# A change to a kernel

A Trainium2 kernel in raw Bass. Each change is traced through the code before it is run; then its result is given, and at the end why.

## The inputs

From the reference program:

~~~python
kernel_name = 'mk_conv_seq_d2_conv_nchw512_r4_c5bf84'
~~~

The reference program's inputs, by name, type and shape:

~~~text
x: float32 [8, 128, 32, 32]
L0_conv_ln1_g: float32 [128]
L0_conv_ln1_b: float32 [128]
L0_conv_in_w: float32 [384, 128]
L0_conv_in_b: float32 [384]
L0_conv_out_w: float32 [128, 128]
L0_conv_out_b: float32 [128]
L0_conv_ln2_g: float32 [128]
L0_conv_ln2_b: float32 [128]
L0_conv_fc1_w: float32 [256, 128]
L0_conv_fc1_b: float32 [256]
L0_conv_fc2_w: float32 [128, 256]
L0_conv_fc2_b: float32 [128]
L1_conv_wq: float32 [64, 128]
L1_conv_bq: float32 [64]
L1_conv_wk: float32 [64, 128]
L1_conv_bk: float32 [64]
L1_conv_wv: float32 [64, 128]
L1_conv_bv: float32 [64]
L1_conv_wo: float32 [128, 64]
L1_conv_bo: float32 [128]
~~~

## The kernel

This version passes the check below. Parts that the changes do not touch are left out, as marked.

~~~python
from contextlib import ExitStack
import concourse.bass as bass
from concourse import mybir
F32 = mybir.dt.float32
F32R = mybir.dt.float32r
BF16 = mybir.dt.bfloat16
ACT = mybir.ActivationFunctionType
ALU = mybir.AluOpType
AXIS_X = mybir.AxisListType.X
IMAGES, C, SIDE = 8, 128, 32
WIN = 8
KEYS = WIN * WIN
TOKENS = SIDE * SIDE
HALF = TOKENS // 2
WH = HALF // KEYS
PAIRS = WH // 2
HEADS, DH = 8, 16
QUADS = 4
HIDDEN = 256
E = 64
EPS = 1e-5
SCORE_SCALE = DH ** -0.5
VB = DH + 1
Q_, K_, O_, F1_, F2_ = 0, 1, 2, 3, 5
class Loop:
    def __init__(self, eng, i):
        self.eng, self.i, self.kept = eng, i, {}
    def number(self, a, b):
        if isinstance(self.i, int):
            return a * self.i + b
        if (a, b) not in self.kept:
            self.kept[a, b] = self.eng.snap(self.i * a + b)
        return self.kept[a, b]
    def half(self, c):
        return Half(self, c)
    def image(self, c, times=1):
        return self.number(times, times * (c + 1))
    def follows(self, c):
        return not isinstance(self.i, int) or self.i + c >= 0
class Half:
    def __init__(self, loop, c):
        self.loop, self.c, self.par = loop, c, c % 2
    def n(self, back=0, times=1):
        return self.loop.number(2 * times, times * (self.c - back + 1))
    def of_parity(self, back=0, times=1):
        return self.loop.number(times, times * ((self.c - back) // 2 + 1))
    def follows(self, back):
        return not isinstance(self.loop.i, int) or 2 * self.loop.i + self.c - back >= 0
def build(nc, x, ln1_g, ln1_b, in_w, in_b, out_w, out_b, ln2_g, ln2_b, fc1_w, fc1_b, fc2_w, fc2_b,
          wq, bq, wk, bk, wv, bv, wo, bo, out):
    ctx = ExitStack()
    with ctx:
        def sb(name, shape, dt=F32):
            return ctx.enter_context(nc.sbuf_tensor(name, shape, dt))
        def sem(name):
            return ctx.enter_context(nc.semaphore(name))
        def sems(name, n):
            return [sem(f"{name}{k}") for k in range(n)]
# ... lines 59 to 114 left out
        hid = sb("hid", [128, 2, HALF])
        hid_h = sb("hid_h", [128, 2, HALF], F32R)
        hid_l = sb("hid_l", [128, 2, HALF], F32R)
        y2 = sb("y2", [C, HALF])
        y2_h = sb("y2_h", [C, 2, HALF], F32R)
        y2_l = sb("y2_l", [C, 2, HALF], F32R)
# ... lines 121 to 124 left out
        m_h = sb("m_h", [C, C], F32R)
        m_l = sb("m_l", [C, C], F32R)
        d_col = sb("d_col", [C, 1])
        out_sb = sb("out_sb", [C, 2, HALF])
        def bank(name, dt=F32):
            return ctx.enter_context(nc.psum_tensor(name, [128, 512], dt))
# ... lines 131 to 133 left out
        p_a = [bank("p_a0"), bank("p_a1")]
        p_c = [bank("p_c0"), bank("p_c1")]
        p_d = bank("p_d")
# ... lines 137 to 140 left out
        ob_kept, w_scaled, w_high, w_ready = sem("ob_kept"), sem("w_scaled"), sem("w_high"), sem("w_ready")
# ... lines 142 to 145 left out
        xnT_ready, xn_high, xn_low, xn_full = sem("xnT_ready"), sem("xn_high"), sem("xn_low"), sem("xn_full")
        q_ready, q_high, q_low, k_ready, k_high, k_low = (
            sem("q_ready"), sem("q_high"), sem("q_low"), sem("k_ready"), sem("k_high"), sem("k_low"))
        v_ready, v_kept = sem("v_ready"), sem("v_kept")
# ... lines 150 to 159 left out
        fc1_ready, hid_high, hid_full, hid_low = sems("fc1_ready", 2), sems("hid_high", 2), sems("hid_full", 2), sems("hid_low", 2)
        fc2_ready, y2_ready, y2_high, y2_low = sem("fc2_ready"), sem("y2_ready"), sem("y2_high"), sem("y2_low")
# ... lines 162 to 164 left out
        fin_ready, fin_kept = sems("fin_ready", 2), sems("fin_kept", 2)
        out_dma = sems("out_dma", 2)
        exp_table, silu_table = sem("exp_table"), sem("silu_table")
        pool_waits, pe_waits, dve_waits = sem("pool_waits"), sem("pe_waits"), sem("dve_waits")
        QKV_W_LOADS, W_LOADS = 4, 16
        def col(k, n=1, rows=128):
            return cols[0:rows, k:k + n]
        def in_windows(half, v):
            return half.rearrange("p (v win row c) -> p v win row c", v=2, win=4, row=WIN)[:, v]
        def in_rows(half, v):
            return half.rearrange("p (v row win c) -> p v win row c", v=2, row=WIN, win=4)[:, v]
        def images(eng, prologue, step_even, step_odd, epilogue):
            prologue(Loop(eng, 0))
            first, last = Loop(eng, 0), Loop(eng, IMAGES - 1)
            step_even(first, more=True, c=False)
            step_odd(first, more=True, d=False)
            with eng.Fori(1, IMAGES - 1) as i:
                body = Loop(eng, i)
                step_even(body, more=True, c=True)
                step_odd(body, more=True, d=True)
            step_even(last, more=False, c=True)
            step_odd(last, more=False, d=True)
            epilogue(last)
        block = ctx.enter_context(nc.Block())
        @block.sync
        def _(sp):
            def load(dst, src, done=w_dma):
                sp.dma_start(dst, src).then_inc(done, 16)
            def column(v, n=1):
                return v.rearrange("(n p) -> p n", n=n)
            x_rows = x.rearrange("b c (h row) win -> b h c (row win)", h=2)
            def load_x(h):
                src = x_rows[h.loop.number(1, h.c // 2), h.par]
                if h.follows(2):
                    sp.wait_ge(xT_ready, h.n(2))
                if h.follows(2):
                    sp.wait_ge(x_res_set, h.n(2))
                sp.dma_start(x_in[:, h.par, :], src).then_inc(x_dma[h.par], 16)
# ... lines 203 to 224 left out
            def spread_q(h):
                sp.wait_ge(q_high, h.n())
                if h.follows(2):
                    sp.wait_ge(scoreT_ready[PAIRS - 1], h.n(2))
                for j in range(QUADS):
                    head_pair = slice(32 * j, 32 * j + 32)
                    sp.dma_start(qd_h[head_pair, h.par, j, :].bitcast(F32), q_h[head_pair, :].bitcast(F32)).then_inc(q_high_dma, 16)
                sp.wait_ge(q_low, h.n())
                for j in range(QUADS):
                    head_pair = slice(32 * j, 32 * j + 32)
                    sp.dma_start(qd_l[head_pair, h.par, j, :].bitcast(F32), q_l[head_pair, :].bitcast(F32)).then_inc(q_low_dma, 16)
            def spread_v(h):
                sp.wait_ge(v_kept, h.n())
                if h.follows(2):
                    sp.wait_ge(attn_ready[PAIRS - 1], h.n(2))
                slot = vd[:, h.par].rearrange("row (p win) a d j -> row p win a (d j)", win=2)
                for a in range(2):
                    for win in range(2):
                        sp.dma_start(slot[64 * a:64 * a + 64, :, win, a, 0:KEYS],
                                     v_tok[64 * win:64 * win + 64, :, 64 * a:64 * a + 64]).then_inc(v_dma, 16)
            def store(loop, c):
                for half in range(2):
                    dst = out.rearrange("b c (h row) win -> b h c (row win)", h=2)[loop.number(1, c), half]
                    sp.wait_ge(fin_kept[half], loop.image(c))
                    sp.dma_start(dst, out_sb[:, half, :]).then_inc(out_dma[half], 16)
            def prologue(loop):
                sp.wait_ge(q_zero_set[0], 2)
                spread_q(loop.half(0))
                sp.wait_ge(v_const_set, 5)
                spread_v(loop.half(0))
                sp.wait_ge(q_zero_set[1], 2)
            def step_even(loop, more, c):
                if more:
                    load_x(loop.half(2))
                spread_q(loop.half(1))
                spread_v(loop.half(1))
            def step_odd(loop, more, d):
                if more:
                    load_x(loop.half(3))
                    spread_q(loop.half(2))
                    spread_v(loop.half(2))
                if d:
                    store(loop, -1)
            def epilogue(loop):
                store(loop, 0)
                for half in range(2):
                    sp.wait_ge(out_dma[half], 16 * IMAGES)
            images(sp, prologue, step_even, step_odd, epilogue)
        @block.gpsimd
        def _(pool):
# ... lines 275 to 278 left out
            pool.wait_ge(ident_set, 2)
            pool.tensor_scalar(neg_ident[:], ident[:], -1.0, None, ALU.mult).then_inc(const_ready, 1)
            pool.memset(minus_half[:], -0.5).then_inc(const_ready, 1)
            pool.memset(vd[:], 0.0).then_inc(v_const_set, 1)
# ... lines 283 to 287 left out
            def waited():
                pool.sem_inc(pool_waits, 1)
            def residual(h):
                pool.wait_ge(x_dma[h.par], h.of_parity(times=16))
                if h.follows(2):
                    pool.wait_ge(y1_ready, h.n(2))
                waited()
                for v in range(2):
                    last = pool.tensor_scalar(in_windows(x_res[:, h.par, :], v), in_rows(x_in[:, h.par, :], v),
                                              out_b2[:, 0:1], None, ALU.add)
                last.then_inc(x_res_set, 1)
            def rstd(h, mv, mv_set, var_set, out_, out_set, read):
                pool.wait_ge(mv_set, h.n())
                if h.follows(1):
                    pool.wait_ge(read, h.n(1))
                waited()
                pool.tensor_scalar(out_[:], mv[:, :, 1], EPS, None, ALU.add).then_inc(var_set, 1)
                pool.wait_ge(var_set, h.n())
                pool.tensor_tensor(out_[:], out_[:], minus_half[:], ALU.pow).then_inc(out_set, 1)
            def hidden_low(h, t):
                pool.wait_ge(hid_high[t], h.n())
                pool.wait_ge(hid_full[t], h.n())
                if h.follows(1):
                    pool.wait_ge(fc2_ready, h.n(1))
                pool.tensor_tensor(hid_l[:, t], hid[:, t], hid_h[:, t].bitcast(F32), ALU.subtract).then_inc(hid_low[t], 1)
            def y2_low_part(h):
                pool.wait_ge(y2_high, h.n())
                pool.tensor_tensor(y2_l[:, h.par], y2[:], y2_h[:, h.par].bitcast(F32), ALU.subtract).then_inc(y2_low, 1)
            def rstd1_of(h):
                rstd(h, mv1, ln1_mv, ln1_var, rstd1, ln1_rstd, xn_tok_set)
            def rstd2_of(h):
                rstd(h, mv2, ln2_mv, ln2_var, rstd2, ln2_rstd, yn_tok_set)
            def prologue(loop):
                rstd1_of(loop.half(0))
                pool.memset(qd_h[:, 1].bitcast(F32), 0.0).then_inc(q_zero_set[1], 1)
                pool.memset(qd_l[:, 1].bitcast(F32), 0.0).then_inc(q_zero_set[1], 1)
                rstd1_of(loop.half(1))
                pool.wait_ge(ob_kept, 1)
                residual(loop.half(0))
            def step(loop, b, with_a, with_next, with_c, with_tail):
                a, next_a, c, tail = loop.half(b.c + 1), loop.half(b.c + 2), loop.half(b.c - 1), loop.half(b.c - 2)
                if with_tail:
                    y2_low_part(tail)
                if with_c:
                    rstd2_of(c)
                if with_a:
                    residual(a)
                if with_next:
                    rstd1_of(next_a)
                if with_c:
                    hidden_low(c, 0)
                    hidden_low(c, 1)
            def step_even(loop, more, c):
                step(loop, loop.half(0), True, more, c, c)
            def step_odd(loop, more, d):
                step(loop, loop.half(1), more, more, True, d)
            def epilogue(loop):
                c = loop.half(1)
                y2_low_part(loop.half(0))
                rstd2_of(c)
                hidden_low(c, 0)
                hidden_low(c, 1)
                y2_low_part(c)
            images(pool, prologue, step_even, step_odd, epilogue)
        @block.tensor
        def _(pe):
            def three_passes(dst, blocks, moving):
                passes = [(weight, moving_part) for (b_h, b_l), (m_h, m_l) in zip(blocks, moving)
                          for weight, moving_part in ((b_h, m_h), (b_h, m_l), (b_l, m_h))]
                for k, (weight, moving_part) in enumerate(passes):
                    last = pe.matmul(dst, weight, moving_part, start=k == 0, stop=k == len(passes) - 1)
                return last
            def weights(b):
                return wh[:, b, :], wl[:, b, :]
            def load_qkv_weights():
                pe.wait_ge(qkv_w_dma, 16 * QKV_W_LOADS)
                for k in range(3):
                    last = pe.transpose(p_score[:, C * k:C * k + C], in_w_rows[:, k, :], ident[:])
                last.then_inc(wT_ready, 1)
                pe.wait_ge(wT_kept, 1)
                for k in range(3):
                    last = pe.matmul(p_d[:, k:k + 1], wT[:, k, :], col(B1), start=True, stop=True)
                last.then_inc(bias_ready, 1)
            def load_weights():
                pe.wait_ge(w_dma, 16 * W_LOADS)
                blocks = [out_w_rows[:]] + [fc1_rows[:, k, :] for k in range(2)] + \
                         [fc2_rows[:, 0:C], fc2_rows[:, C:2 * C]] + [kv_rows[:]]
                for k, weight in enumerate(blocks):
                    pe.transpose(p_c[k // 4][:, C * (k % 4):C * (k % 4) + C], weight, ident[:])
                pe.transpose(p_c[1][0:E, 2 * C:3 * C], wo_rows[:], ident[:]).then_inc(wT_ready, 1)
            def load_biases():
                pe.wait_ge(wT_kept, 2)
                pe.wait_ge(bias_kept, 1)
                for k in range(2):
                    pe.matmul(p_d[:, 3 + k:4 + k], wT[:, 4 + k, :], col(B2), start=True, stop=True)
                pe.matmul(p_d[:, 8:9], wT[:, 3, :], qkv_b[:, 2:3], start=True, stop=True).then_inc(bias_ready, 1)
            def a_transpose(h):
                pe.wait_ge(x_dma[h.par], h.of_parity(times=16))
                if h.follows(1):
                    pe.wait_ge(v_kept, h.n(1))
                for t in range(4):
                    last = pe.transpose(p_a[0][:, C * t:C * t + C], x_in[:, h.par, C * t:C * t + C], ident[:])
                last.then_inc(xT_ready, 1)
            def a_back(h):
                pe.wait_ge(xn_tok_set, h.n())
                if h.follows(1):
                    pe.wait_ge(k_high, h.n(1))
                if h.follows(1):
                    pe.wait_ge(k_low, h.n(1))
                for t in range(4):
                    last = pe.transpose(p_a[1][:, C * t:C * t + C], xn_tok[:, t, :], ident[:])
                last.then_inc(xnT_ready, 1)
            def a_q(h):
                pe.wait_ge(xn_high, h.n())
                pe.wait_ge(xn_low, h.n())
                three_passes(p_a[0][:], [weights(Q_)], [(xn_h[:], xn_l[:])]).then_inc(q_ready, 1)
            def a_k(h):
                pe.wait_ge(xn_full, h.n())
                three_passes(p_a[1][:], [weights(K_)], [(xn_h[:], xn_l[:])]).then_inc(k_ready, 1)
            def a_v(h):
                pe.wait_ge(q_high, h.n())
                pe.wait_ge(q_low, h.n())
                for p in range(PAIRS):
                    last = pe.matmul(p_a[0][:, C * p:C * p + C], xn[:, C * p:C * p + C], wv_cols[:],
                                     start=True, stop=True)
                last.then_inc(v_ready, 1)
            def b_score(h, p):
                if p == 0:
                    pe.wait_ge(q_high_dma, h.n(times=16 * QUADS))
                    pe.wait_ge(kd_high[0], h.n())
                    pe.wait_ge(kd_high[1], h.n())
# ... lines 419 to 428 left out
            def b_scoreT(h, p):
                pe.wait_ge(max_wide_ready[p], h.n())
                if p == 0:
                    pe.wait_ge(q_low_dma, h.n(times=16 * QUADS))
                    pe.wait_ge(kd_ready, h.n())
                    if h.follows(1):
                        pe.wait_ge(probs_ready[PAIRS - 1], h.n(1))
                else:
                    pe.wait_ge(probs_ready[p - 1], h.n())
                dst = p_scoreT[:].rearrange("row (win j q) -> row win j q", win=2, j=QUADS)
                for j in range(QUADS):
                    pe.matmul(dst[:, :, j, :], max_wide[:, p % 2, 2 * j:2 * j + 2, :],
                              neg_ident[:], start=j == 0, stop=False, skip_group_check=True)
                for win in range(2):
                    window = 2 * p + win
                    for k, (kd, qd) in enumerate(((kd_h, qd_h), (kd_h, qd_l), (kd_l, qd_h))):
                        last = pe.matmul(dst[:, win], kd[:, h.par, window], qd[:, h.par, :, KEYS * window:KEYS * (window + 1)],
                                         start=False, stop=win == 1 and k == 2, skip_group_check=True)
                last.then_inc(scoreT_ready[p], 1)
            def b_attn(h, p):
                pe.wait_ge(probs_ready[p], h.n())
                if p == 0:
                    pe.wait_ge(v_dma, h.n(times=16 * 4))
                    if h.follows(1):
                        pe.wait_ge(o_tok_ready[PAIRS - 1], h.n(1))
                else:
                    pe.wait_ge(o_tok_ready[p - 1], h.n())
                for win in range(2):
                    for j in range(QUADS):
                        last = pe.matmul(p_attn[64 * win:64 * win + 64, 2 * VB * j:2 * VB * (j + 1)],
                                         probs[:, p % 2, win, j, :],
                                         vd[:, h.par, 2 * p + win, :, :, j].rearrange("row a d -> row (a d)"),
                                         start=True, stop=True)
                last.then_inc(attn_ready[p], 1)
            def c_transpose(h):
                pe.wait_ge(o_tok_ready[PAIRS - 1], h.n())
                if h.follows(1):
                    pe.wait_ge(hid_high[0], h.n(1))
                if h.follows(1):
                    pe.wait_ge(hid_full[0], h.n(1))
                for p in range(PAIRS):
                    last = pe.transpose(p_c[0][:, C * p:C * p + C], o_tok[:, p, :], ident[:])
                last.then_inc(oT_ready, 1)
            def c_project(h):
                pe.wait_ge(o_high, h.n())
                pe.wait_ge(o_low, h.n())
                three_passes(p_c[0][:], [weights(O_)], [(o_h[:], o_l[:])]).then_inc(proj_ready, 1)
            def c_yT(h):
                pe.wait_ge(y1_ready, h.n())
                for t in range(4):
                    last = pe.transpose(p_c[0][:, C * t:C * t + C], y1[:, h.par, C * t:C * t + C], ident[:])
                last.then_inc(yT_ready, 1)
            def c_back(h):
                pe.wait_ge(yn_tok_set, h.n())
                for t in range(4):
                    last = pe.transpose(p_c[0][:, C * t:C * t + C], yn_tok[:, t, :], ident[:])
                last.then_inc(ynT_ready, 1)
            def c_fc1(h, t):
                pe.wait_ge(yn_high, h.n())
                pe.wait_ge(yn_low, h.n())
                if t == 1:
                    if h.follows(1):
                        pe.wait_ge(kv_kept, h.n(1))
                three_passes(p_c[t][:], [weights(F1_ + t)], [(yn_h[:], yn_l[:])]).then_inc(fc1_ready[t], 1)
            def c_fc2(h):
                pe.wait_ge(hid_high[0], h.n())
                pe.wait_ge(hid_low[0], h.n())
                pe.wait_ge(hid_high[1], h.n())
                pe.wait_ge(hid_low[1], h.n())
                three_passes(p_c[1][:], [weights(F2_), weights(F2_ + 1)],
                             [(hid_h[:, t], hid_l[:, t]) for t in range(2)]).then_inc(fc2_ready, 1)
            def c_kv(h):
                pe.wait_ge(y2_ready, h.n())
                for t in range(4):
                    last = pe.matmul(p_c[1][:, C * t:C * t + C], y2[:, C * t:C * t + C], wT[:, 8, :],
                                     start=True, stop=True)
                last.then_inc(kv_ready, 1)
            def d_kvT(loop, c):
                pe.wait_ge(kv_kept, loop.number(2, 2 * c + 2))
                if loop.follows(c - 1):
                    pe.wait_ge(fin_kept[1], loop.image(c - 1))
                for n in range(8):
                    tile = kv_tok[:, n // 4, n % 4]
                    last = pe.matmul(p_d[0:E, 0:E], tile[:, E:2 * E], tile[:, 0:E], start=n == 0, stop=n == 7)
                last.then_inc(kvT_ready, 1)
            def d_bT(loop, c):
                pe.wait_ge(kvT_kept, loop.image(c))
                pe.sem_inc(pe_waits, 1)
                pe.matmul(p_d[0:E, 0:C], kvT[:], wT[0:E, 9, :], start=True, stop=True).then_inc(bT_ready, 1)
            def d_mT(loop, c):
                pe.wait_ge(bT_kept, loop.image(c))
                pe.matmul(p_d[:, 0:C], wq_rows[:], bT[:], start=True, stop=True)
                pe.matmul(p_d[:, C:C + 1], bT[:], col(BQ, rows=E), start=True, stop=True).then_inc(mT_ready, 1)
            def d_final(loop, c, half):
                if half == 0:
                    pe.wait_ge(m_high, loop.image(c))
                    pe.wait_ge(m_low, loop.image(c))
                    pe.wait_ge(d_kept, loop.image(c))
                    pe.wait_ge(y2_low, loop.number(2, 2 * c + 2))
                else:
                    pe.wait_ge(fin_kept[0], loop.image(c))
                three_passes(p_d[:], [(m_h[:], m_l[:])], [(y2_h[:, half], y2_l[:, half])]).then_inc(fin_ready[half], 1)
            def prologue(loop):
                a = loop.half(0)
                pe.wait_ge(ident_set, 2)
                a_transpose(a)
                load_qkv_weights()
                a_back(a)
                pe.wait_ge(w_ready, 1)
                a_q(a)
                a_k(a)
                a_v(a)
                load_weights()
                a_transpose(loop.half(1))
                load_biases()
                pe.wait_ge(const_ready, 4)
            def step(loop, b, with_a, with_next, with_c, with_tail, with_d):
                a, next_a, c, tail = loop.half(b.c + 1), loop.half(b.c + 2), loop.half(b.c - 1), loop.half(b.c - 2)
                b_score(b, 0)
                if with_c:
                    c_transpose(c)
                if with_a:
                    a_back(a)
                b_score(b, 1)
                b_scoreT(b, 0)
                if with_c:
                    c_project(c)
                b_score(b, 2)
                if with_tail:
                    c_fc2(tail)
                b_attn(b, 0)
                if with_c:
                    c_yT(c)
                if with_a:
                    a_q(a)
                if with_tail:
                    c_kv(tail)
                b_scoreT(b, 1)
                b_score(b, 3)
                if with_d:
                    d_kvT(loop, -1)
                if with_a:
                    a_k(a)
                b_attn(b, 1)
                if with_a:
                    a_v(a)
                if with_d:
                    d_bT(loop, -1)
                b_scoreT(b, 2)
                if with_d:
                    d_mT(loop, -1)
                if with_next:
                    a_transpose(next_a)
                if with_c:
                    c_back(c)
                b_attn(b, 2)
                if with_d:
                    d_final(loop, -1, 0)
                b_scoreT(b, 3)
                if with_c:
                    c_fc1(c, 0)
                    c_fc1(c, 1)
                if with_d:
                    d_final(loop, -1, 1)
                b_attn(b, 3)
            def step_even(loop, more, c):
                step(loop, loop.half(0), True, more, c, c, False)
                if not c:
                    pe.wait_ge(w_ready, 2)
            def step_odd(loop, more, d):
                step(loop, loop.half(1), more, more, True, d, d)
            def epilogue(loop):
                c = loop.half(1)
                c_fc2(loop.half(0))
                c_transpose(c)
                c_kv(loop.half(0))
                c_project(c)
                c_yT(c)
                c_back(c)
                c_fc1(c, 0)
                c_fc1(c, 1)
                c_fc2(c)
                c_kv(c)
                d_kvT(loop, 0)
                d_bT(loop, 0)
                d_mT(loop, 0)
                d_final(loop, 0, 0)
                d_final(loop, 0, 1)
            images(pe, prologue, step_even, step_odd, epilogue)
        @block.scalar
        def _(act):
            def load_exp_table(h):
                if h.follows(1):
                    act.wait_ge(exp_table, h.n(1))
                act.activation(table_sink[:, 0:1], ident[:, 0:1], ACT.Exp).then_inc(exp_table, 1)
            def load_silu_table(h):
                if h.follows(1):
                    act.wait_ge(silu_table, h.n(1))
                act.activation(table_sink[:, 1:2], ident[:, 0:1], ACT.Silu).then_inc(silu_table, 1)
            def a_xn(h):
                act.wait_ge(xnT_ready, h.n())
                if h.follows(1):
                    act.wait_ge(q_ready, h.n(1))
                if h.follows(1):
                    act.wait_ge(v_ready, h.n(1))
                for dst, done in ((xn_h, xn_high), (xn, xn_full)):
                    for v in range(2):
                        last = act.activation(in_windows(dst[:], v), in_rows(p_a[1][:], v), ACT.Copy)
                    last.then_inc(done, 1)
            def a_q(h):
                act.wait_ge(q_ready, h.n())
                if h.follows(1):
                    act.wait_ge(q_high_dma, h.n(1, times=16 * QUADS))
                act.activation(q_h[:], p_a[0][:], ACT.Identity, bias=qkv_b[:, 0:1]).then_inc(q_high, 1)
            def a_k(h):
                act.wait_ge(k_ready, h.n())
                if h.follows(1):
                    act.wait_ge(kd_high[0], h.n(1))
                if h.follows(1):
                    act.wait_ge(kd_high[1], h.n(1))
                act.activation(k_h[:], p_a[1][:], ACT.Identity, bias=qkv_b[:, 1:2]).then_inc(k_high, 1)
            def a_k_block(h, a):
                if h.follows(2):
                    act.wait_ge(scoreT_ready[PAIRS - 1], h.n(2))
                act.wait_ge(k_high, h.n())
                act.activation(kd_h[:, h.par, :, a, :], k_h[:].bitcast(F32).rearrange("p (win k) -> p win k", k=KEYS),
                               ACT.Copy, scale=head_a[:, a:a + 1]).then_inc(kd_high[a], 1)
            def a_v(h):
                act.wait_ge(v_ready, h.n())
                if h.follows(1):
                    act.wait_ge(v_dma, h.n(1, times=16 * 4))
                act.activation(v_tok[:], p_a[0][:], ACT.Copy).then_inc(v_kept, 1)
            def b_exp(h, p):
                act.wait_ge(scoreT_ready[p], h.n())
                if p < 2:
                    if h.follows(1):
                        act.wait_ge(attn_ready[p + 2], h.n(1))
                else:
                    act.wait_ge(attn_ready[p - 2], h.n())
                act.activation(probs[:, p % 2], p_scoreT[:].rearrange("row (win j q) -> row win j q", win=2, j=QUADS),
                               ACT.Exp, scale=SCORE_SCALE).then_inc(probs_ready[p], 1)
            def b_widen(h, p):
                act.wait_ge(max_ready[p], h.n())
                act.wait_ge(scoreT_ready[p - 2], h.n())
                act.activation(max_wide[:, p % 2], row_max[:, p % 2].unsqueeze(2).to_broadcast([128, HEADS, KEYS]),
                               ACT.Copy).then_inc(max_wide_ready[p], 1)
            def c_y2(h):
                act.wait_ge(y2_ready, h.n())
                if h.follows(2):
                    act.wait_ge(fin_ready[h.par], h.of_parity(2))
                act.activation(y2_h[:, h.par], y2[:], ACT.Copy).then_inc(y2_high, 1)
            def c_o(h):
                act.wait_ge(oT_ready, h.n())
                if h.follows(1):
                    act.wait_ge(proj_ready, h.n(1))
                act.activation(o_h[:], p_c[0][:], ACT.Copy).then_inc(o_high, 1)
            def c_yn(h):
                act.wait_ge(ynT_ready, h.n())
                if h.follows(1):
                    act.wait_ge(fc1_ready[1], h.n(1))
                act.activation(yn_h[:], p_c[0][:], ACT.Copy).then_inc(yn_high, 1)
            def c_silu(h, t):
                act.wait_ge(fc1_ready[t], h.n())
                if h.follows(1):
                    act.wait_ge(fc2_ready, h.n(1))
                if h.follows(1):
                    act.wait_ge(hid_low[t], h.n(1))
                act.activation(hid_h[:, t], p_c[t][:], ACT.Silu, bias=fc1_b2[:, t:t + 1]).then_inc(hid_high[t], 1)
                act.activation(hid[:, t], p_c[t][:], ACT.Silu, bias=fc1_b2[:, t:t + 1]).then_inc(hid_full[t], 1)
            def d_out(loop, c, half):
                act.wait_ge(fin_ready[half], loop.image(c))
                if loop.follows(c - 1):
                    act.wait_ge(out_dma[half], loop.image(c - 1, times=16))
                for v in range(2):
                    last = act.activation(in_rows(out_sb[:, half, :], v), in_windows(p_d[:], v), ACT.Identity,
                                          bias=d_col[:, 0:1])
                last.then_inc(fin_kept[half], 1)
            def prologue(loop):
                a = loop.half(0)
                act.wait_ge(ident_set, 2)
                act.activation(table_sink[:, 2:3], ident[:, 0:1], ACT.Exp)
                act.wait_ge(const_ready, 4)
                act.wait_ge(bias_kept, 1)
                a_xn(a)
                a_q(a)
                a_k(a)
                a_k_block(a, 0)
                a_k_block(a, 1)
                a_v(a)
            def step(loop, b, with_a, with_next, with_c, with_tail, with_d):
                a, next_a, c, tail = loop.half(b.c + 1), loop.half(b.c + 2), loop.half(b.c - 1), loop.half(b.c - 2)
                if with_c:
                    c_o(c)
                load_exp_table(b)
                if with_a:
                    a_xn(a)
                b_exp(b, 0)
                b_widen(b, 2)
                if with_tail:
                    c_y2(tail)
                if with_a:
                    a_q(a)
                b_exp(b, 1)
                if with_a:
                    a_k(a)
                    a_k_block(a, 0)
                    a_v(a)
                    a_k_block(a, 1)
                b_exp(b, 2)
                b_widen(b, 3)
                if with_c:
                    c_yn(c)
                if with_d:
                    d_out(loop, -1, 0)
                b_exp(b, 3)
                load_silu_table(b)
                if with_c:
                    c_silu(c, 0)
                    c_silu(c, 1)
                if with_d:
                    d_out(loop, -1, 1)
            def step_even(loop, more, c):
                step(loop, loop.half(0), True, more, c, c, False)
            def step_odd(loop, more, d):
                step(loop, loop.half(1), more, more, True, d, d)
            def epilogue(loop):
                c = loop.half(1)
                c_y2(loop.half(0))
                c_o(c)
                c_yn(c)
                c_silu(c, 0)
                c_silu(c, 1)
                c_y2(c)
                d_out(loop, 0, 0)
                d_out(loop, 0, 1)
            images(act, prologue, step_even, step_odd, epilogue)
        @block.vector
        def _(dve):
            dve.memset(qd_h[:, 0].bitcast(F32), 0.0).then_inc(q_zero_set[0], 1)
            dve.memset(qd_l[:, 0].bitcast(F32), 0.0).then_inc(q_zero_set[0], 1)
            dve.wait_ge(ident_set, 2)
            heads = ident[:].rearrange("p (j a d) -> p a j d", j=QUADS, a=2)
            for a in range(2):
                dve.tensor_reduce(head_a[:, a:a + 1], heads[:, a], mybir.AxisListType.XY, ALU.add).then_inc(const_ready, 1)
            def load_qkv_weights():
                dve.wait_ge(wT_ready, 1)
                dve.tensor_copy(wT[:, 0:3, :], p_score[:, 0:3 * C]).then_inc(wT_kept, 1)
                dve.wait_ge(wT_kept, 1)
                dve.tensor_scalar(w_full[:, Q_:K_ + 1, :], wT[:, 0:2, :], col(G1), None, ALU.mult)
                dve.tensor_scalar(wv_cols[:].rearrange("p (a d j) -> p a d j", a=2, d=DH),
                                  wT[:, 2, :].rearrange("p (j a d) -> p a d j", j=QUADS, a=2), col(G1), None, ALU.mult
                                  ).then_inc(w_scaled, 1)
                dve.wait_ge(w_scaled, 1)
                dve.tensor_copy(wh[:, 0:2], w_full[:, 0:2]).then_inc(w_high, 1)
                dve.wait_ge(w_high, 1)
                dve.tensor_tensor(wl[:, 0:2], w_full[:, 0:2], wh[:, 0:2].bitcast(F32), ALU.subtract).then_inc(w_ready, 1)
                dve.wait_ge(bias_ready, 1)
                dve.tensor_tensor(qkv_b[:], p_d[:, 0:3], col(INB, 3), ALU.add).then_inc(bias_kept, 1)
            def load_weights():
                dve.wait_ge(wT_ready, 2)
                dve.tensor_copy(wT[:, 3:7, :], p_c[0][:])
                dve.tensor_copy(wT[0:E, 9, :], p_c[1][0:E, 2 * C:3 * C])
                dve.tensor_copy(wT[:, 7:9, :], p_c[1][:, 0:2 * C]).then_inc(wT_kept, 1)
            def load_biases():
                dve.wait_ge(bias_ready, 2)
                dve.tensor_tensor(fc1_b2[:], p_d[:, 3:5], col(FC1B, 2), ALU.add)
                dve.tensor_tensor(out_b2[:], p_d[:, 8:9], col(OUTB), ALU.add).then_inc(ob_kept, 1)
            def split_weights():
                dve.wait_ge(wT_kept, 2)
                dve.tensor_copy(w_full[:, O_, :], wT[:, 3, :])
                dve.tensor_scalar(w_full[:, F1_:F1_ + 2, :], wT[:, 4:6, :], col(G2), None, ALU.mult)
                dve.tensor_copy(w_full[:, F2_:F2_ + 2, :], wT[:, 6:8, :]).then_inc(w_scaled, 1)
                dve.wait_ge(w_scaled, 2)
                dve.tensor_copy(wh[:, 2:7], w_full[:, 2:7]).then_inc(w_high, 1)
                dve.wait_ge(w_high, 2)
                dve.tensor_tensor(wl[:, 2:7], w_full[:, 2:7], wh[:, 2:7].bitcast(F32), ALU.subtract).then_inc(w_ready, 1)
            def statistics(h, src, ready, stats, stats_set, mv, mv_set, read):
                dve.wait_ge(ready, h.n())
# ... lines 807 to 811 left out
                dve.wait_ge(stats_set, h.n())
                dve.sem_inc(dve_waits, 1)
                for t in range(4):
                    last = dve.bn_aggr(mv[:, t, :], stats[:, t, :])
                last.then_inc(mv_set, 1)
            def normalise(h, dst, src, mv, rstd, rstd_set, done, read):
                dve.wait_ge(rstd_set, h.n())
                if h.follows(1):
                    dve.wait_ge(read, h.n(1))
                for t in range(4):
                    last = dve.tensor_scalar(dst[:, t, :], src[:, C * t:C * t + C], mv[:, t, 0:1], rstd[:, t:t + 1],
                                             ALU.subtract, ALU.mult)
                last.then_inc(done, 1)
            def a_stats(h):
                statistics(h, p_a[0], xT_ready, stats1, ln1_stats, mv1, ln1_mv, xn_tok_set)
            def a_norm(h):
                normalise(h, xn_tok, p_a[0], mv1, rstd1, ln1_rstd, xn_tok_set, xnT_ready)
            def a_xn(h):
                dve.wait_ge(xn_full, h.n())
                if h.follows(1):
                    dve.wait_ge(k_ready, h.n(1))
                for v in range(2):
                    last = dve.tensor_tensor(in_windows(xn_l[:], v), in_rows(p_a[1][:], v),
                                             in_windows(xn_h[:].bitcast(F32), v), ALU.subtract)
                last.then_inc(xn_low, 1)
            def a_q(h):
                dve.wait_ge(q_high, h.n())
                if h.follows(1):
                    dve.wait_ge(q_low_dma, h.n(1, times=16 * QUADS))
                dve.scalar_tensor_tensor(q_l[:], p_a[0][:], qkv_b[:, 0:1], q_h[:].bitcast(F32),
                                         ALU.add, ALU.subtract).then_inc(q_low, 1)
            def a_k(h):
                dve.wait_ge(k_high, h.n())
                if h.follows(1):
                    dve.wait_ge(kd_ready, h.n(1))
                dve.scalar_tensor_tensor(k_l[:], p_a[1][:], qkv_b[:, 1:2], k_h[:].bitcast(F32),
                                         ALU.add, ALU.subtract).then_inc(k_low, 1)
            def a_k_low_blocks(h):
                if h.follows(2):
                    dve.wait_ge(scoreT_ready[PAIRS - 1], h.n(2))
                dve.wait_ge(k_low, h.n())
                for a in range(2):
                    last = dve.tensor_scalar(kd_l[:, h.par, :, a, :],
                                             k_l[:].bitcast(F32).rearrange("p (win k) -> p win k", k=KEYS),
                                             head_a[:, a:a + 1], None, ALU.mult)
                last.then_inc(kd_ready, 1)
            def b_max(h, p):
                dve.wait_ge(score_ready[p], h.n())
                if p < 2:
                    if h.follows(1):
                        dve.wait_ge(max_wide_ready[p + 2], h.n(1))
                else:
                    dve.wait_ge(max_wide_ready[p - 2], h.n())
                dve.tensor_reduce(row_max[:, p % 2], p_score[:].rearrange("row (h k) -> row h k", h=HEADS), AXIS_X, ALU.max
                                  ).then_inc(max_ready[p], 1)
            def b_widen_first(h, p):
                dve.wait_ge(max_ready[p], h.n())
                if h.follows(1):
                    dve.wait_ge(scoreT_ready[p + 2], h.n(1))
                dve.tensor_copy(max_wide[:, p], row_max[:, p].unsqueeze(2).to_broadcast([128, HEADS, KEYS])
                                ).then_inc(max_wide_ready[p], 1)
            def b_norm(h, p):
                dve.wait_ge(attn_ready[p], h.n())
                if p == 0:
                    if h.follows(1):
                        dve.wait_ge(oT_ready, h.n(1))
                heads = p_attn[:, 0:HEADS * VB].rearrange("row (h d) -> row h d", h=HEADS)
                dve.reciprocal(inv_sum[:], heads[:, :, DH]).then_inc(inv_ready[p], 1)
                dve.wait_ge(inv_ready[p], h.n())
                dve.tensor_tensor(o_tok[:, p, :].rearrange("row (h d) -> row h d", h=HEADS), heads[:, :, 0:DH],
                                  inv_sum[:].unsqueeze(2).to_broadcast([128, HEADS, DH]), ALU.mult
                                  ).then_inc(o_tok_ready[p], 1)
            def c_o(h):
                dve.wait_ge(o_high, h.n())
                if h.follows(1):
                    dve.wait_ge(proj_ready, h.n(1))
                dve.tensor_tensor(o_l[:], p_c[0][:], o_h[:].bitcast(F32), ALU.subtract).then_inc(o_low, 1)
            def c_y1(h):
                dve.wait_ge(proj_ready, h.n())
                dve.wait_ge(x_res_set, h.n())
                if h.follows(2):
                    dve.wait_ge(y2_ready, h.n(2))
                dve.tensor_tensor(y1[:, h.par], p_c[0][:], x_res[:, h.par, :], ALU.add).then_inc(y1_ready, 1)
            def c_stats(h):
                statistics(h, p_c[0], yT_ready, stats2, ln2_stats, mv2, ln2_mv, yn_tok_set)
            def c_norm(h):
                normalise(h, yn_tok, p_c[0], mv2, rstd2, ln2_rstd, yn_tok_set, ynT_ready)
            def c_yn(h):
                dve.wait_ge(yn_high, h.n())
                dve.tensor_tensor(yn_l[:], p_c[0][:], yn_h[:].bitcast(F32), ALU.subtract).then_inc(yn_low, 1)
            def c_y2(h):
                dve.wait_ge(fc2_ready, h.n())
                if h.follows(1):
                    dve.wait_ge(y2_low, h.n(1))
                dve.wait_ge(y1_ready, h.n())
                dve.scalar_tensor_tensor(y2[:], p_c[1][:], col(FC2B), y1[:, h.par], ALU.add, ALU.add).then_inc(y2_ready, 1)
            def c_kv(h):
                dve.wait_ge(kv_ready, h.n())
                if h.follows(2):
                    dve.wait_ge(kvT_ready, h.of_parity(2))
                dve.tensor_tensor(kv_tok[:, h.par], p_c[1][:].rearrange("row (t e) -> row t e", t=4),
                                  kv_bias[:].unsqueeze(1).to_broadcast([128, 4, 2 * E]), ALU.add).then_inc(kv_kept, 1)
            def d_kvT(loop, c):
                dve.wait_ge(kvT_ready, loop.image(c))
                dve.tensor_scalar(kvT[:], p_d[0:E, 0:E], 1.0 / TOKENS, None, ALU.mult).then_inc(kvT_kept, 1)
            def d_bT(loop, c):
                dve.wait_ge(bT_ready, loop.image(c))
                dve.tensor_copy(bT[:], p_d[0:E, 0:C]).then_inc(bT_kept, 1)
            def d_mT(loop, c):
                dve.wait_ge(mT_ready, loop.image(c))
                if loop.follows(c - 1):
                    dve.wait_ge(fin_ready[1], loop.image(c - 1))
                if loop.follows(c - 1):
                    dve.wait_ge(fin_kept[1], loop.image(c - 1))
                dve.tensor_tensor(mT[:], p_d[:, 0:C], ident[:], ALU.add).then_inc(mT_kept, 1)
                dve.tensor_tensor(d_col[:], p_d[:, C:C + 1], col(BO), ALU.add).then_inc(d_kept, 1)
                dve.wait_ge(mT_kept, loop.image(c))
                dve.tensor_copy(m_h[:], mT[:]).then_inc(m_high, 1)
                dve.wait_ge(m_high, loop.image(c))
                dve.tensor_tensor(m_l[:], mT[:], m_h[:].bitcast(F32), ALU.subtract).then_inc(m_low, 1)
            def prologue(loop):
                a = loop.half(0)
                a_stats(a)
                load_qkv_weights()
                a_norm(a)
                a_xn(a)
                a_q(a)
                a_k(a)
                a_k_low_blocks(a)
                load_weights()
                a_stats(loop.half(1))
                load_biases()
                a_norm(loop.half(1))
            def step(loop, b, with_a, with_next, with_c, with_tail, with_d):
                a, next_a, c, tail = loop.half(b.c + 1), loop.half(b.c + 2), loop.half(b.c - 1), loop.half(b.c - 2)
                b_max(b, 0)
                b_widen_first(b, 0)
                if with_c:
                    c_o(c)
                b_max(b, 1)
                b_widen_first(b, 1)
                if with_c:
                    c_y1(c)
                b_max(b, 2)
                if with_a:
                    a_xn(a)
                if with_tail:
                    c_y2(tail)
                b_norm(b, 0)
                if with_c:
                    c_stats(c)
                if with_a:
                    a_q(a)
                if with_tail:
                    c_kv(tail)
                b_max(b, 3)
                if with_d:
                    d_kvT(loop, -1)
                if with_a:
                    a_k(a)
                if with_c:
                    c_norm(c)
                if with_d:
                    d_bT(loop, -1)
                b_norm(b, 1)
                if with_d:
                    d_mT(loop, -1)
                if with_next:
                    a_stats(next_a)
                if with_c:
                    c_yn(c)
                b_norm(b, 2)
                if with_a:
                    a_k_low_blocks(a)
                if with_next:
                    a_norm(next_a)
                b_norm(b, 3)
            def step_even(loop, more, c):
                step(loop, loop.half(0), True, more, c, c, False)
                if not c:
                    split_weights()
            def step_odd(loop, more, d):
                step(loop, loop.half(1), more, more, True, d, d)
            def epilogue(loop):
                c = loop.half(1)
                c_y2(loop.half(0))
                c_o(c)
                c_kv(loop.half(0))
                c_y1(c)
                c_stats(c)
                c_norm(c)
                c_yn(c)
                c_y2(c)
                c_kv(c)
                d_kvT(loop, 0)
                d_bT(loop, 0)
                d_mT(loop, 0)
            images(dve, prologue, step_even, step_odd, epilogue)
_INS = ['x', 'L0_conv_ln1_g', 'L0_conv_ln1_b', 'L0_conv_in_w', 'L0_conv_in_b', 'L0_conv_out_w', 'L0_conv_out_b',
        'L0_conv_ln2_g', 'L0_conv_ln2_b', 'L0_conv_fc1_w', 'L0_conv_fc1_b', 'L0_conv_fc2_w', 'L0_conv_fc2_b',
        'L1_conv_wq', 'L1_conv_bq', 'L1_conv_wk', 'L1_conv_bk', 'L1_conv_wv', 'L1_conv_bv', 'L1_conv_wo', 'L1_conv_bo']
def kernel(**inputs):
    import numpy as np
    import concourse.bacc as bacc
    from concourse.bass_utils import run_bass_kernel_spmd
    nc = bacc.Bacc("TRN2", target_bir_lowering=False, num_devices=1)
    arrays, args = {}, []
    for name in _INS:
        a = np.ascontiguousarray(inputs[name])
        arrays[f"in_{name}"] = a
        args.append(nc.dram_tensor(f"in_{name}", a.shape, mybir.dt.from_np(a.dtype), kind="ExternalInput").ap())
    args.append(nc.dram_tensor("out", (IMAGES, C, SIDE, SIDE), F32, kind="ExternalOutput").ap())
    build(nc, *args)
    result = run_bass_kernel_spmd(nc, [arrays], core_ids=[0])
    return result.results[0]["out"]
~~~

## The check

Each version is built for the chip and then run in the instruction-level simulator with its race detector on. The run must end, and the outputs must be finite and agree with the reference within bounds. A version can fail by a data race, a semaphore race, a deadlock, NaN or inf, wrong values, a read of memory that it has not written, or a refusal by the build. The simulator fills memory that was never written with NaN and refuses most reads of bytes that still belong to an earlier tile.

## Change 1, to the kernel above

~~~diff
--- before.py
+++ after.py
@@ -343,10 +343,8 @@
                 step(loop, loop.half(1), more, more, True, d)
             def epilogue(loop):
                 c = loop.half(1)
+                rstd2_of(c)
                 y2_low_part(loop.half(0))
-                rstd2_of(c)
-                hidden_low(c, 0)
-                hidden_low(c, 1)
                 y2_low_part(c)
             images(pool, prologue, step_even, step_odd, epilogue)
         @block.tensor
@@ -472,6 +470,7 @@
             def c_project(h):
                 pe.wait_ge(o_high, h.n())
                 pe.wait_ge(o_low, h.n())
+                pe.wait_ge(w_ready, 2)
                 three_passes(p_c[0][:], [weights(O_)], [(o_h[:], o_l[:])]).then_inc(proj_ready, 1)
             def c_yT(h):
                 pe.wait_ge(y1_ready, h.n())
@@ -519,15 +518,15 @@
                 pe.wait_ge(bT_kept, loop.image(c))
                 pe.matmul(p_d[:, 0:C], wq_rows[:], bT[:], start=True, stop=True)
                 pe.matmul(p_d[:, C:C + 1], bT[:], col(BQ, rows=E), start=True, stop=True).then_inc(mT_ready, 1)
-            def d_final(loop, c, half):
+            def d_final(loop, c, half, dst):
                 if half == 0:
                     pe.wait_ge(m_high, loop.image(c))
                     pe.wait_ge(m_low, loop.image(c))
                     pe.wait_ge(d_kept, loop.image(c))
                     pe.wait_ge(y2_low, loop.number(2, 2 * c + 2))
-                else:
+                elif dst is p_d:
                     pe.wait_ge(fin_kept[0], loop.image(c))
-                three_passes(p_d[:], [(m_h[:], m_l[:])], [(y2_h[:, half], y2_l[:, half])]).then_inc(fin_ready[half], 1)
+                three_passes(dst[:], [(m_h[:], m_l[:])], [(y2_h[:, half], y2_l[:, half])]).then_inc(fin_ready[half], 1)
             def prologue(loop):
                 a = loop.half(0)
                 pe.wait_ge(ident_set, 2)
@@ -583,27 +582,25 @@
                     c_back(c)
                 b_attn(b, 2)
                 if with_d:
-                    d_final(loop, -1, 0)
+                    d_final(loop, -1, 0, p_d)
                 b_scoreT(b, 3)
                 if with_c:
                     c_fc1(c, 0)
                     c_fc1(c, 1)
                 if with_d:
-                    d_final(loop, -1, 1)
+                    d_final(loop, -1, 1, p_d)
                 b_attn(b, 3)
             def step_even(loop, more, c):
                 step(loop, loop.half(0), True, more, c, c, False)
-                if not c:
-                    pe.wait_ge(w_ready, 2)
             def step_odd(loop, more, d):
                 step(loop, loop.half(1), more, more, True, d, d)
             def epilogue(loop):
                 c = loop.half(1)
+                c_transpose(c)
+                c_project(c)
                 c_fc2(loop.half(0))
-                c_transpose(c)
+                c_yT(c)
                 c_kv(loop.half(0))
-                c_project(c)
-                c_yT(c)
                 c_back(c)
                 c_fc1(c, 0)
                 c_fc1(c, 1)
@@ -612,8 +609,9 @@
                 d_kvT(loop, 0)
                 d_bT(loop, 0)
                 d_mT(loop, 0)
-                d_final(loop, 0, 0)
-                d_final(loop, 0, 1)
+                d_final(loop, 0, 0, p_d)
+                pe.wait_ge(v_kept, 2 * IMAGES)
+                d_final(loop, 0, 1, p_a[0])
             images(pe, prologue, step_even, step_odd, epilogue)
         @block.scalar
         def _(act):
@@ -753,14 +751,13 @@
                 step(loop, loop.half(1), more, more, True, d, d)
             def epilogue(loop):
                 c = loop.half(1)
+                c_o(c)
                 c_y2(loop.half(0))
-                c_o(c)
                 c_yn(c)
                 c_silu(c, 0)
                 c_silu(c, 1)
                 c_y2(c)
                 d_out(loop, 0, 0)
-                d_out(loop, 0, 1)
             images(act, prologue, step_even, step_odd, epilogue)
         @block.vector
         def _(dve):
@@ -827,7 +824,7 @@
             def a_norm(h):
                 normalise(h, xn_tok, p_a[0], mv1, rstd1, ln1_rstd, xn_tok_set, xnT_ready)
             def a_xn(h):
-                dve.wait_ge(xn_full, h.n())
+                dve.wait_ge(xn_high, h.n())
                 if h.follows(1):
                     dve.wait_ge(k_ready, h.n(1))
                 for v in range(2):
@@ -929,6 +926,18 @@
                 dve.tensor_copy(m_h[:], mT[:]).then_inc(m_high, 1)
                 dve.wait_ge(m_high, loop.image(c))
                 dve.tensor_tensor(m_l[:], mT[:], m_h[:].bitcast(F32), ALU.subtract).then_inc(m_low, 1)
+            def hidden_low(h, t):
+                dve.wait_ge(hid_high[t], h.n())
+                dve.wait_ge(hid_full[t], h.n())
+                dve.wait_ge(fc2_ready, h.n(1))
+                dve.tensor_tensor(hid_l[:, t], hid[:, t], hid_h[:, t].bitcast(F32), ALU.subtract).then_inc(hid_low[t], 1)
+            def d_out_last(loop):
+                dve.wait_ge(fin_ready[1], loop.image(0))
+                dve.wait_ge(out_dma[1], loop.image(-1, times=16))
+                for v in range(2):
+                    last = dve.tensor_scalar(in_rows(out_sb[:, 1, :], v), in_windows(p_a[0][:], v), d_col[:, 0:1],
+                                             None, ALU.add)
+                last.then_inc(fin_kept[1], 1)
             def prologue(loop):
                 a = loop.half(0)
                 a_stats(a)
@@ -938,8 +947,8 @@
                 a_q(a)
                 a_k(a)
                 a_k_low_blocks(a)
+                a_stats(loop.half(1))
                 load_weights()
-                a_stats(loop.half(1))
                 load_biases()
                 a_norm(loop.half(1))
             def step(loop, b, with_a, with_next, with_c, with_tail, with_d):
@@ -958,6 +967,8 @@
                 if with_tail:
                     c_y2(tail)
                 b_norm(b, 0)
+                if not with_c:
+                    split_weights()
                 if with_c:
                     c_stats(c)
                 if with_a:
@@ -988,24 +999,25 @@
                 b_norm(b, 3)
             def step_even(loop, more, c):
                 step(loop, loop.half(0), True, more, c, c, False)
-                if not c:
-                    split_weights()
             def step_odd(loop, more, d):
                 step(loop, loop.half(1), more, more, True, d, d)
             def epilogue(loop):
                 c = loop.half(1)
+                c_o(c)
+                c_y1(c)
                 c_y2(loop.half(0))
-                c_o(c)
+                c_stats(c)
                 c_kv(loop.half(0))
-                c_y1(c)
-                c_stats(c)
                 c_norm(c)
                 c_yn(c)
+                hidden_low(c, 0)
+                hidden_low(c, 1)
                 c_y2(c)
                 c_kv(c)
                 d_kvT(loop, 0)
                 d_bT(loop, 0)
                 d_mT(loop, 0)
+                d_out_last(loop)
             images(dve, prologue, step_even, step_odd, epilogue)
 _INS = ['x', 'L0_conv_ln1_g', 'L0_conv_ln1_b', 'L0_conv_in_w', 'L0_conv_in_b', 'L0_conv_out_w', 'L0_conv_out_b',
         'L0_conv_ln2_g', 'L0_conv_ln2_b', 'L0_conv_fc1_w', 'L0_conv_fc1_b', 'L0_conv_fc2_w', 'L0_conv_fc2_b',
~~~

### Trace

1. The diff in order:
 - Pool epilogue: `rstd2_of(c)` goes first and `hidden_low` leaves for DVE (hid_l, hid_low).
 - PE `c_project`: gains `pe.wait_ge(w_ready, 2)`, and the wait after the first `step_even` goes.
 - PE `d_final`: takes `dst`; the last half goes to p_a[0] behind `v_kept` 16.
 - PE epilogue: reordered (p_c banks).
 - ACT epilogue: `c_o` goes first and the last `d_out` is dropped.
 - DVE `a_xn`: waits on `xn_high` instead of `xn_full` (bank p_a[1], xn_l).
 - DVE: new `hidden_low` and `d_out_last`.
 - DVE prologue: `a_stats(half(1))` precedes `load_weights`.
 - DVE `split_weights`: moves into the first step.
 - DVE epilogue: reordered.

2. Pool epilogue: can it block? `rstd2_of(c)` needs ln2_mv from DVE `c_stats(c)`. DVE reaches that after `c_o`, `c_y1` and `c_y2(half 0)`. `c_y2(half 0)` wants y2_low of half -1, which Pool did in the last `step_odd` as `tail`. `c_y1(c)` wants y2_ready two halves back, which is also half -1 and done. y2_low of half 0 is needed only by `c_y2(c)`, later on. No cycle arises here.

3. PE epilogue run against the others.
 - `c_transpose(c)` waits o_tok_ready and the previous hid_high[0] and hid_full[0], so p_c[0] is free.
 - `c_project` needs o_high (ACT `c_o`, now first) and o_low (DVE `c_o`, first).
 - `c_fc2(half 0)` writes p_c[1] after hid_high[1] and hid_low[1]. The latter follows hid_full[1], so both silu reads are over.
 - `c_yT(c)` needs y1_ready, given by DVE `c_y1` before `c_y2(half 0)`.
 - `c_kv(half 0)` needs y2_ready, and `c_stats` is fed by the earlier `c_yT`.
 - `c_fc1(c, 1)` waits kv_kept of half 0, which DVE gives before `c_norm`.
 Every wait has a producer earlier in this interleaving.

4. DVE `hidden_low`: are the hid_low increments from two engines ordered? Counts 1..15 come from Pool and 16 from DVE. DVE first waits `fc2_ready, h.n(1)` = 15. PE raised that after waiting hid_low 15 on both t. The sixteenth increment is therefore after all Pool ones, and the hid_l overwrite is after PE's read. hid_high and hid_full at 16 cover the two inputs.

5. w_ready: who reads wh[2:7] before the value 2? The first `step_even` has no c or tail, so only slots 0 and 1 are used. The first `step_odd` meets `c_project` before `c_fc1` or `c_fc2`, and it waits for 2. DVE raises 2 in the first step, the only call with `with_c` false. Inside `split_weights` the waits (wT_kept 2, w_scaled 2, w_high 2) are all raised by DVE itself earlier. In the loop, 2 is a constant already reached. This closes.

6. DVE prologue order: `a_stats(half 1)` needs xT_ready 2. PE's `load_weights` waits only w_dma, and `a_transpose(half 1)` waits x_dma and v_kept 1 from ACT, neither of which needs wT_kept 2. `load_biases` on PE waits wT_kept 2, which DVE gives after the stats. The inner lines of `statistics` are left out, but the visible order has no cycle.

7. The final half in p_a[0]: who last used that bank? The last `a_norm` read is ordered by xn_tok_set in `a_back`, the DVE `a_q` read by q_low in PE `a_v`, and the ACT `a_v` read by v_kept. Halves number 16, so v_kept 16 is the last. y2_low 2*7+2 = 16 covers y2 half 1. `dst is p_d` is false, so fin_kept[0] is skipped, which suits a different bank from p_d.

8. `d_out_last`:
 - fin_ready[1] reaches 8; out_dma[1] 16*7 = 112 frees out_sb[:, 1].
 - d_col was written by DVE itself; PE waited d_kept 8 before the matmuls behind fin_ready[1], so the read is ordered.
 - fin_kept[1] gets seven from ACT and the eighth from DVE. `d_mT(loop, 0)` waited for 7 beforehand, which orders the two.
 - Views are [128, 4, 8, 8] on both sides, as in `a_xn`; a PSUM fp32 source and SBUF output are legal for DVE.
 SP's store of image 7 waits fin_kept[1] 8. This closes.

9. DVE `a_xn`: what did `xn_full` order? ACT runs `for dst, done in ((xn_h, xn_high), (xn, xn_full))`: two copies from p_a[1] into xn_h, with xn_high on the second, then two more copies from p_a[1] into xn, then xn_full. DVE formerly read p_a[1] after all four. Now it waits `dve.wait_ge(xn_high, h.n())` and reads `in_rows(p_a[1][:], v)`.

 Data first: xn_h is complete at xn_high, xn_l is not touched by ACT, and both engines only read p_a[1]. There is no hazard on values. PE `a_k` writes p_a[1] after xn_full, and after xn_low through the earlier `a_q`, so neither read is overwritten.

10. Does the bank allow the two reads? p_a[1] is one 2 KiB bank over 128 partitions, so ACT and DVE use the same bank in all four quadrants. The Trainium skill's page on PSUM says that any two different engines on one bank and quadrant collide, a ScalarE read with a VectorE read included. It says the hardware does not arbitrate and that reads can return wrong data.

 First trip, prologue half 0: ACT copies v=0 and v=1 to xn_h and xn_high becomes 1. ACT then starts the xn copies with no further wait. DVE has finished `a_norm(half 0)`, its `follows(1)` wait is off, and xn_high 1 is its only gate. Both streams therefore start together, each 2 × 256 elements per partition. A middle trip has the same lack of order; k_ready of the previous half says nothing about ACT's present copies.

11. Does any line elsewhere order them? xn_full is waited on only by PE `a_k`, which comes after `a_q` and so after xn_low. ACT waits for nothing from DVE between its two pairs. The pair is unordered in both directions, for all 16 halves. The other two-engine reads here stay ordered, for example: DVE `a_q` waits q_high, `c_o` waits o_high, and `c_yn` waits yn_high, each following ACT's only read of that bank.

12. Weighing: the reorderings, the handed-over semaphores and the p_a[0] output close. The first fault met is the simultaneous ACT and DVE read of bank p_a[1] in the prologue, which nothing separates. The remaining doubt is whether the detector counts two reads as a PSUM bank conflict; the values themselves would otherwise agree. The forecast is a bank conflict reported as a data race.

Verdict before the run: it fails with a data race (chance of passing: 27 in 100).

### Result

The version failed with a data race.

~~~text
PsumBankConflict: PSUM bank conflict (core 0): DVE READ(p_a1) and the earlier Activation READ(p_a1) both use PSUM bank 4, partitions 0-31, and nothing orders them: the earlier instruction is Activation instruction #5 and engine DVE is only synchronized with Activation instructions through #3.
Prior Instruction I-1808 : ACT Activation out=[dt.float32@xn_set+256:[[512, 128], [1, 256]]] in=[dt.float32@p_a1_set+256:[[512, 128], [8, 4], [32, 8], [1, 8]], 0, 1, 0] func=ActivationFunctionType.Copy  update:S[xn_full]++1
Current Instruction I-2252 : DVE TensorTensor wait:S[xn_high]>=1 out=[dt.float32r@xn_l_set:[[512, 128], [1, 256]]] in=[dt.float32@p_a1_set:[[512, 128], [8, 4], [32, 8], [1, 8]], dt.float32@xn_h_set:[[512, 128], [1, 256]]] op=AluOpType.subtract 
~~~

## Trying a fix

Steps 10 and 11 found this fault: I-1808 is the `v=1` copy that raises `xn_full`, and I-2252 waits only for `xn_high` 1, which leaves Activation #5 unordered on bank 4. A repair must put DVE `a_xn` behind `xn_full`, as only the changed wait is at fault.

~~~diff
--- before.py
+++ after.py
@@ -825,5 +825,5 @@
                 normalise(h, xn_tok, p_a[0], mv1, rstd1, ln1_rstd, xn_tok_set, xnT_ready)
             def a_xn(h):
-                dve.wait_ge(xn_high, h.n())
+                dve.wait_ge(xn_full, h.n())
                 if h.follows(1):
                     dve.wait_ge(k_ready, h.n(1))
~~~

ACT raises `xn_full` after all four copies out of `p_a[1]`, so the DVE reads follow both pairs and `xn_h` is complete too. ACT needs nothing from this DVE step to get there, so no cycle arises. The remaining risk is a fault hidden behind the first: the `hid_low` and `fin_kept[1]` handovers, `p_a[0]` for the last half, or the reordered epilogues. Their counts close on the printed lines, and only the left-out lines stay in doubt. Chance of passing: 88 in 100.

The patched version passed the check.

The run confirms that with DVE `a_xn` back on `xn_full` the check passes; the patched version was not run on a chip. The patch cures the fault with a real order behind all four ScalarE reads. It gives up the overlap of the VectorE subtract with the two `xn` copies, which is one line of the change. The try's "A repair must put DVE `a_xn` behind `xn_full`" says too much. Another place, untested, is ScalarE's loop: copying `xn` first would put `xn_high` last, and the changed wait could stay.

## Why change 1 failed

The rule comes from the Trainium skill's PSUM page: two engines may not use one bank and quadrant at the same time, reads included; the check reports such a pair when nothing orders the two. Before the change, the wait on `xn_full` protected these lines, since ScalarE raises it on the last of its four `a_xn` reads of that bank; its later read in `a_k` waits for `k_ready`, which follows `xn_low`.

On a chip (not run) the page says such reads raise `PSUM_COLLISION` and mostly return wrong data when they overlap, so harm is possible there too.

The trace in hindsight. The forecast before the first run was right. Steps 9 and 10 decided it: step 9 found that `xn_high` precedes two more ScalarE reads of p_a[1], and step 10 applied the read-against-read bank rule. Both findings hold, but step 9's "There is no hazard on values" is true only of the order of writes and reads: by the page that step 10 cites, colliding reads can return wrong data. Step 11's "ACT's only read of that bank" is true only of the data then in the bank. ScalarE's `a_v` reads p_a[0] again and its `c_silu(c, 0)` reads p_c[0] again, but PE's refill waits for `q_low` or `yn_low` first, so those reads are ordered too. Step 2 says too much with "needed only by `c_y2(c)`": PE's `d_final(loop, 0, 0, p_d)` waits for y2_low 16 and reads the same half's `y2_l`, but that comes later still and makes no cycle. The closing doubt of step 12, "whether the detector counts two reads as a PSUM bank conflict", is settled by the message: it does. Step 6 left the inner lines of `statistics` open; since the patched version differs from the failing one only in this wait, the other reorderings pass the simulator too. The handover of `hid_low` and `fin_kept[1]` and the output in p_a[0] are among the changes that the patched version keeps.

To carry over. When a wait on PSUM data is moved to an earlier semaphore of the same producer engine, list every access to the same bank and quadrants that the old wait ordered and the new one does not, reads included, and check that something else orders each of them; operand readiness alone does not make the move safe.
